# Reordered attention pipeline across the tensor, scalar, vector and GpSimd engines, with the value matmuls split into single calls and interleaved with the score matmuls

A Trainium2 kernel in raw Bass, reviewed for correctness before it was run.

## The reference

~~~python
import numpy as np
import jax
import jax.numpy as jnp
def _softmax(x, axis=-1):
    return jax.nn.softmax(x, axis=axis)
def _gelu(x):
    return jax.nn.gelu(x, approximate=True)
def _silu(x):
    return jax.nn.silu(x)
def _sigmoid(x):
    return jax.nn.sigmoid(x)
def _layernorm(x, axis=-1, eps=1e-05):
    m = jnp.mean(x, axis=axis, keepdims=True)
    v = jnp.var(x, axis=axis, keepdims=True)
    return (x - m) / jnp.sqrt(v + eps)
def _scatter_add(tgt, idx, src, axis=0):
    return tgt.at[idx].add(src)
def _segment_sum(src, seg, n):
    return jax.ops.segment_sum(src, seg, n)
kernel_name = 'mk_seq_preln_d1_jaxref_r8_1b57e4'
def setup_inputs(seed: int=0):
    np.random.seed(seed)
    _w = jnp.asarray
    def _L0_attn_setup():
        import jax, jax.numpy as jnp
        import numpy as np
        B, T, C, H = (4, 128, 128, 16)
        D = C // H
        def _expmap0_split(u):
            mink = -u[..., :1] ** 2 + jnp.sum(u[..., 1:] ** 2, axis=-1, keepdims=True)
            nomin = jnp.sqrt(jnp.maximum(mink, 1e-08))
            time = jnp.cosh(nomin)
            space = jnp.sinh(nomin) * u[..., 1:] / nomin
            return (time, space)
        key = jax.random.key(seed)
        ks = jax.random.split(key, 6)
        s = 1.0 / np.sqrt(C)
        return {'x': jax.random.normal(ks[0], (B, T, C), jnp.float32), 'W_qkv': jax.random.normal(ks[1], (C, 3 * C), jnp.float32) * s, 'b_qkv': jnp.zeros((3 * C,), jnp.float32), 'W_out': jax.random.normal(ks[2], (C, C), jnp.float32) * s, 'b_out': jnp.zeros((C,), jnp.float32), 'w_sur': jax.random.normal(ks[3], (C,), jnp.float32) * s, 'b_sur': jnp.zeros((), jnp.float32), 'threshold': jnp.float32(0.5)}
    _L0_attn_in = _L0_attn_setup()
    def _L0_ffn_setup():
        import jax, jax.numpy as jnp
        import numpy as np
        DIM = 128
        HIDDEN = 384
        SCALE = 1.0 / 127.0
        def _dequant(w_int, dtype):
            return w_int.astype(dtype) * jnp.asarray(SCALE, dtype)
        key = jax.random.key(seed)
        k_x, k_g, k_u, k_d = jax.random.split(key, 4)
        x = jax.random.normal(k_x, (4, 256, DIM), dtype=jnp.float32)
        w_gate = jax.random.randint(k_g, (HIDDEN, DIM), -127, 128, dtype=jnp.int32)
        w_up = jax.random.randint(k_u, (HIDDEN, DIM), -127, 128, dtype=jnp.int32)
        w_down = jax.random.randint(k_d, (DIM, HIDDEN), -127, 128, dtype=jnp.int32)
        return {'x': x, 'w_gate': w_gate, 'w_up': w_up, 'w_down': w_down}
    _L0_ffn_in = _L0_ffn_setup()
    _d = {'L0_attn_x': _L0_attn_in['x'], 'L0_attn_W_qkv': _L0_attn_in['W_qkv'], 'L0_attn_b_qkv': _L0_attn_in['b_qkv'], 'L0_attn_W_out': _L0_attn_in['W_out'], 'L0_attn_b_out': _L0_attn_in['b_out'], 'L0_attn_w_sur': _L0_attn_in['w_sur'], 'L0_attn_b_sur': _L0_attn_in['b_sur'], 'L0_attn_threshold': _L0_attn_in['threshold'], 'L0_ffn_w_gate': _L0_ffn_in['w_gate'], 'L0_ffn_w_up': _L0_ffn_in['w_up'], 'L0_ffn_w_down': _L0_ffn_in['w_down']}
    _x0 = _d['L0_attn_x']
    _d['L0_attn_x'] = jax.random.normal(jax.random.fold_in(jax.random.key(seed), 1), (2, 1024, 128), dtype=_x0.dtype)
    del _x0
    return _d
def reference(L0_attn_x, L0_attn_W_qkv, L0_attn_b_qkv, L0_attn_W_out, L0_attn_b_out, L0_attn_w_sur, L0_attn_b_sur, L0_attn_threshold, L0_ffn_w_gate, L0_ffn_w_up, L0_ffn_w_down):
    def _L0_attn_ref(x, W_qkv, b_qkv, W_out, b_out, w_sur, b_sur, threshold):
        import jax, jax.numpy as jnp
        import numpy as np
        B, T, C, H = (4, 128, 128, 16)
        D = C // H
        def _expmap0_split(u):
            mink = -u[..., :1] ** 2 + jnp.sum(u[..., 1:] ** 2, axis=-1, keepdims=True)
            nomin = jnp.sqrt(jnp.maximum(mink, 1e-08))
            time = jnp.cosh(nomin)
            space = jnp.sinh(nomin) * u[..., 1:] / nomin
            return (time, space)
        Bx, Tx, Cx = x.shape
        importance = jax.nn.sigmoid(jnp.einsum('btc,c->bt', x, w_sur) + b_sur)
        spikes = (importance > threshold).astype(x.dtype)
        spike_mask = spikes[:, None, :, None]
        qkv = x @ W_qkv + b_qkv
        qkv = qkv.reshape(Bx, Tx, 3, H, D).transpose(2, 0, 3, 1, 4)
        q, k, v = (qkv[0], qkv[1], qkv[2])
        tq, sq = _expmap0_split(q)
        tk, sk = _expmap0_split(k)
        neg_inner = jnp.einsum('bhie,bhje->bhij', tq, tk) - jnp.einsum('bhid,bhjd->bhij', sq, sk)
        dist = jnp.arccosh(jnp.maximum(neg_inner, 1.0 + 1e-07))
        scores = -dist ** 2 / np.sqrt(D)
        causal = jnp.tril(jnp.ones((Tx, Tx), dtype=bool))
        scores = jnp.where(causal[None, None], scores, -jnp.inf)
        attn = jax.nn.softmax(scores, axis=-1) * spike_mask
        y = jnp.einsum('bhij,bhjd->bhid', attn, v)
        y = y.transpose(0, 2, 1, 3).reshape(Bx, Tx, Cx)
        return y @ W_out + b_out
    def _L0_ffn_ref(x, w_gate, w_up, w_down):
        import jax, jax.numpy as jnp
        import numpy as np
        DIM = 128
        HIDDEN = 384
        SCALE = 1.0 / 127.0
        def _dequant(w_int, dtype):
            return w_int.astype(dtype) * jnp.asarray(SCALE, dtype)
        wg = _dequant(w_gate, x.dtype)
        wu = _dequant(w_up, x.dtype)
        wd = _dequant(w_down, x.dtype)
        gate = jnp.einsum('bsd,hd->bsh', x, wg)
        up = jnp.einsum('bsd,hd->bsh', x, wu)
        h = jax.nn.silu(gate) * up
        return jnp.einsum('bsh,dh->bsd', h, wd)
    x = L0_attn_x
    x = x + _L0_attn_ref(_layernorm(x, axis=-1), L0_attn_W_qkv, L0_attn_b_qkv, L0_attn_W_out, L0_attn_b_out, L0_attn_w_sur, L0_attn_b_sur, L0_attn_threshold)
    x = x + _L0_ffn_ref(_layernorm(x, axis=-1), L0_ffn_w_gate, L0_ffn_w_up, L0_ffn_w_down)
    return x
_drawn_inputs = setup_inputs
def setup_inputs(seed=0):
    import zlib
    import numpy as np
    out = dict(_drawn_inputs(seed))
    spreads = {'L0_attn_b_qkv': (0.0, 0.1), 'L0_attn_b_out': (0.0, 0.1)}
    factors = {}
    for name, (base, spread) in spreads.items():
        noise = np.random.default_rng([zlib.crc32(name.encode()), seed]).standard_normal(out[name].shape)
        drawn = base * np.exp(spread * noise) if base else spread * noise
        out[name] = jnp.asarray(drawn.astype(out[name].dtype))
    for name, factor in factors.items():
        out[name] = (out[name] * factor).astype(out[name].dtype)
    return out
~~~

## The kernel before

This version passed the check below.

~~~python
import numpy as np
import concourse.bass as bass
from concourse import mybir
from contextlib import ExitStack
fp32 = mybir.dt.float32
bf16 = mybir.dt.bfloat16
i32 = mybir.dt.int32
ALU = mybir.AluOpType
ACT = mybir.ActivationFunctionType
AX = mybir.AxisListType
P = 128
B, T, C, H, HID = 2, 1024, 128, 16, 384
D = C // H
NT = T // P
TT = B * NT
U = 4
G = B * H // U
QUADS = H // U
BANK = 512
OFF = [t * (t + 1) // 2 * P for t in range(NT + 1)]
FU = OFF[NT]
FB = FU + NT
ZW = FB + NT // 2
VW = D + 1
PARTS = 3
ROWS = 64
NZB, NTB = 2, 3
Z0, T0, O0, S0 = 0, NZB, NZB + NTB, NZB + NTB + 2
PIECES = [(t, c) for t in range(NT) for c in range(t // 4 + 1)]
NP = len(PIECES)
BINS = [[(0, 0)], [(0, 1), (0, 3)], [(0, 2), (1, 6)], [(1, 0)], [(1, 1)], [(1, 2)], [(1, 3)], [(1, 4)],
        [(1, 5), (1, 7)]]
NB = len(BINS)
def width(c, jt):
    return (4 * c + 4 - max(jt, 4 * c)) * P
PLACE = {blk: (k, sum(width(*b) for b in bin_[:i])) for k, bin_ in enumerate(BINS) for i, blk in enumerate(bin_)}
BATCH = [(0, 0), (1, 0), (1, 4)]
NSTK = 11 * 16
def unit(g, u):
    return g * U + u
def prev(g, h):
    return [(g, 0), (g, 1)] if h else [(g - 1, 2), (g - 1, 3)]
def prev2(g, h):
    return [(g - 1, 2 * h), (g - 1, 2 * h + 1)]
def after(g, h):
    return [(g + 1, 0), (g + 1, 1)] if h else [(g, 2), (g, 3)]
EPS_LN = 1e-5
ONE_EPS = float(np.float32(1.0 + 1e-7))
MASKED = 1e35
SIGMA = 2.0 ** 0.5
NW = 3 * C + 1
QKV_BANKS = (2, 3, 4, 7)
HB = HID // P
COSH = [1 / 2, 1 / 24, 1 / 720, 1 / 40320, 1 / 3628800]
SINH = [1 / 6, 1 / 120, 1 / 5040, 1 / 362880, 1 / 39916800]
def layer(nc, x, w_qkv, b_qkv, w_out, b_out, w_sur, b_sur, threshold, w_gate, w_up, w_down, out):
    with ExitStack() as ctx:
        def sb(name, shape, dt=fp32):
            return ctx.enter_context(nc.sbuf_tensor(name, shape, dt))
        def sem(name):
            return ctx.enter_context(nc.semaphore(name))
        parts = nc.dram_tensor("qk_parts", [2, B * H, PARTS * D, T], bf16, kind="Internal").ap()
        Z = sb("Z", [P, U, ZW])
        X = sb("X", [P, 2, FB])
        xres = sb("xres", [P, TT, C])
        Y = sb("Y", [P, TT, C])
        V9 = sb("V9", [P, G, NT * U * VW])
        Vg = sb("Vg", [P, NT, U, VW])
        PT = sb("PT", [P, 2, NB, BANK])
        Qs = sb("Qs", [P, 2, T], bf16)
        Ks = sb("Ks", [P, 2, T], bf16)
        Dg = sb("Dg", [P, 2, NT, P], bf16)
        yS = sb("yS", [P, 4, BANK])
        sel = sb("sel", [P, VW])
        W = sb("W", [P, NW])
        Wb = sb("Wb", [P, NW])
        Wo = sb("Wo", [P, C])
        bo = sb("bo", [P, C])
        thr = sb("thr", [P, 1])
        wT = sb("wT", [P, 3 * HB, P])
        ident = sb("ident", [P, P])
        identb = sb("identb", [P, P], bf16)
        nident = sb("nident", [P, P])
        onesb = sb("onesb", [P, P], bf16)
        maskb = sb("maskb", [P, P], bf16)
        epsln = sb("epsln", [P, 1])
        mhalf = sb("mhalf", [P, 1])
        phalf = sb("phalf", [P, 1])
        st6 = sb("st6", [P, TT, 6])
        mv = sb("mv", [P, TT, 2])
        sd = sb("sd", [P, TT])
        rstd = sb("rstd", [P, TT])
        sur = sb("sur", [P, TT])
        sg = sb("sg", [P, TT])
        spike = sb("spike", [P, G, NT])
        den = sb("den", [P, U, NT])
        PS = ctx.enter_context(nc.psum_tensor("PS", [P, 8, BANK], fp32))
        uq = X[:, 0, 0:TT * 2 * C].rearrange("p (t c) -> p t c", t=TT)
        usq = X[:, 1, 0:TT * 2 * C]
        wf = Y[:].rearrange("p t c -> p (t c)")[:, 0:3 * HB * P]
        xn = X[:, 1, 0:TT * C].rearrange("p (t c) -> p t c", t=TT)
        xnT = Z[:, 0, 0:TT * P]
        split = Z[:, 2:4, 0:PARTS * B * T // 2].bitcast(bf16).rearrange("p s (n t) -> p s n t", n=PARTS)
        small = [Z[:, 0, TT * P + 512 * i:TT * P + 512 * (i + 1)] for i in range(5)] + \
                [Z[:, 1, 512 * i:512 * (i + 1)] for i in range(9)]
        mk, mc, n0, rn, n2, ex, ei, ch, sh, co, p1, p2, cs, tmp = small
        msk = tmp.bitcast(i32)
        wint = PT[:, 1, :, :].rearrange("p k c -> p (k c)").bitcast(i32)[:, 0:3 * HB * P].rearrange(
            "p (a d) -> p a d", d=P)
        rem = PT[:, 0]
        x1 = Z[:, 0, 0:TT * C].rearrange("p (t c) -> p t c", t=TT)
        yT = Z[:, 1, 0:TT * P]
        xn2 = Z[:, 2, 0:TT * C].rearrange("p (t c) -> p t c", t=TT)
        xn2T = Z[:, 3, 0:TT * P]
        sil = X[:, 0, 0:2 * BANK].rearrange("p (n t) -> p n t", n=2)
        hT = X[:, 1, 0:2 * HB * BANK].rearrange("p (n a t) -> p n a t", n=2, a=HB)
        res = X[:, 0, 2 * BANK:6 * BANK].rearrange("p (n t c) -> p n t c", n=4, t=4)
        x_in = [sem(f"x_in{n}") for n in range(4)]
        w_in, wo_in, wi_in = sem("w_in"), sem("wo_in"), sem("wi_in")
        consts, wf_ready = sem("consts"), sem("wf_ready")
        dve_s, pool_s = sem("dve_s"), sem("pool_s")
        var_ready, sd_ready, xn_ready, tr_ready, tr_copied = (sem(n) for n in (
            "var_ready", "sd_ready", "xn_ready", "tr_ready", "tr_copied"))
        qkv_ready, qkv_used, usq_ready, mk_ready, root_ready, n2_ready, ex_ready, hat_ready = (sem(n) for n in (
            "qkv_ready", "qkv_used", "usq_ready", "mk_ready", "root_ready", "n2_ready", "ex_ready", "hat_ready"))
        sur_ready, sg_ready = sem("sur_ready"), sem("sg_ready")
        hatT_ready, h1_ready, r1_ready, h2_ready, h3_ready = (sem(n) for n in (
            "hatT_ready", "h1_ready", "r1_ready", "h2_ready", "h3_ready"))
        stored = sem("stored")
        stacks = [sem(f"stacks{u}") for u in range(U)]
        unit_in, half_summed = sem("unit_in"), sem("half_summed")
        z_ready, z_used, roots_ready, sum_ready, log_ready, sq_ready, diag_ready, v_ready = (sem(n) for n in (
            "z_ready", "z_used", "roots_ready", "sum_ready", "log_ready", "sq_ready", "diag_ready", "v_ready"))
        t_ready, p_ready, pv_done, o_saved, den_step, y_norm = (sem(n) for n in (
            "t_ready", "p_ready", "pv_done", "o_saved", "den_step", "y_norm"))
        e_yT, e_yTc, e_at, e_x1, e_var, e_sd, e_xn, e_xT, e_xTc, e_gu, e_sil, e_h, e_dn, e_res, e_out = (
            sem("e_" + n) for n in ("yT", "yTc", "at", "x1", "var", "sd", "xn", "xT", "xTc", "gu", "sil", "h",
                                    "dn", "res", "out"))
        block = ctx.enter_context(nc.Block())
        @block.sync
        def _(sp):
            xt = x.rearrange("b (t p) c -> p (b t) c", p=P)
            for n in range(4):
                sp.dma_start(xres[:, 4 * n:4 * n + 4, :], xt[:, 4 * n:4 * n + 4, :]).then_inc(x_in[n], 16)
            sp.dma_start(wint[:, 0:HB, :], w_gate.rearrange("(a p) d -> p a d", p=P)).then_inc(wi_in, 16)
            sp.dma_start(wint[:, HB:2 * HB, :], w_up.rearrange("(a p) d -> p a d", p=P)).then_inc(wi_in, 16)
            sp.dma_start(wint[:, 2 * HB:3 * HB, :], w_down.rearrange("d (a h) -> d a h", a=HB)).then_inc(wi_in, 16)
            for b in range(B):
                sp.wait_ge(h3_ready, 4 * (b + 1))
                for s in range(2):
                    for n in range(PARTS):
                        sp.dma_start(
                            parts[s, b * H:(b + 1) * H, n * D:(n + 1) * D, :],
                            split[:, s, n, b * T:(b + 1) * T]).then_inc(stored, 16)
            def load_stacks(n, u):
                r0, pr = ROWS * (u % 2), u // 2
                for first, reps, part in ((0, 3, 0), (24, 3, 1), (48, 2, 2)):
                    src = parts[0, bass.ds(n, 1), part * D:(part + 1) * D, :].rearrange("o d t -> (o d) t")
                    for rep in range(reps):
                        a = r0 + first + rep * D
                        sp.dma_start(Qs[a:a + D, pr, :], src).then_inc(stacks[u], 16)
                for first, rows in ((0, 24), (24, 24), (48, 16)):
                    src = parts[1, bass.ds(n, 1), 0:rows, :].rearrange("o d t -> (o d) t")
                    sp.dma_start(Ks[r0 + first:r0 + first + rows, pr, :], src).then_inc(stacks[u], 16)
            sp.wait_ge(stored, 16 * 2 * PARTS * B)
            for u in range(U):
                load_stacks(u, u)
            with sp.Fori(0, G - 1) as g:
                for u in range(U):
                    sp.wait_ge(z_ready, g * (U * NP) + (u + 1) * NP)
                    load_stacks(g * U + (U + u), u)
            ot = out.rearrange("b (t p) c -> p (b t) c", p=P)
            for n in range(4):
                sp.wait_ge(e_res, n + 1)
                sp.dma_start(ot[:, 4 * n:4 * n + 4, :], res[:, n]).then_inc(e_out, 16)
            sp.wait_ge(e_out, 64)
        @block.gpsimd
        def _(pool):
            nc.gpsimd.memset(ident[:], 0.0).then_inc(pool_s, 1)
            nc.gpsimd.memset(maskb[:], 0.0).then_inc(pool_s, 1)
            nc.gpsimd.memset(V9[:], 1.0).then_inc(consts, 1)
            nc.gpsimd.memset(onesb[:], 1.0).then_inc(consts, 1)
            pool.wait_ge(pool_s, 2)
            nc.gpsimd.affine_select(out=ident[:], in_=ident[:], compare_op=ALU.not_equal, fill=1.0, base=0,
                                    pattern=[[-1, P]], channel_multiplier=1).then_inc(pool_s, 1)
            nc.gpsimd.affine_select(out=maskb[:], in_=maskb[:], compare_op=ALU.is_ge, fill=MASKED, base=0,
                                    pattern=[[-1, P]], channel_multiplier=1).then_inc(consts, 1)
            pool.wait_ge(pool_s, 3)
            nc.gpsimd.tensor_copy(identb[:], ident[:]).then_inc(consts, 1)
            nc.gpsimd.tensor_scalar(nident[:], ident[:], -1.0, 0.0, ALU.mult, ALU.add).then_inc(consts, 1)
            pool.wait_ge(wi_in, 48)
            nc.gpsimd.tensor_scalar(wf, wint.rearrange("p a d -> p (a d)"),
                                    float(np.float32(1.0 / 127.0)), 0.0, ALU.mult, ALU.add).then_inc(wf_ready, 1)
            pool.wait_ge(qkv_used, TT)
            with pool.Fori(0, G) as g:
                for u in range(U):
                    if u == 2:
                        pool.wait_ge(y_norm, g + 1)
                        nc.gpsimd.tensor_copy(
                            Vg[:].rearrange("p t u w -> p (t u w)"),
                            V9[:].rearrange("p g w -> p (g w)")[:, bass.ds(g * (NT * U * VW), NT * U * VW)]
                        ).then_inc(v_ready, 1)
                    if u >= 2:
                        pool.wait_ge(t_ready, g * (U * NB) + NB * (u - 1))
                    pool.wait_ge(sq_ready, g * U + (u + 1))
                    nc.gpsimd.tensor_tensor(
                        Dg[:, u % 2], nident[:].unsqueeze(1).to_broadcast([P, NT, P]),
                        Z[:, u, FU:FB].unsqueeze(2).to_broadcast([P, NT, P]), ALU.mult).then_inc(diag_ready, 1)
        @block.scalar
        def _(act):
            act.dma_start(W[:, 0:3 * C], w_qkv).then_inc(w_in, 16)
            act.dma_start(W[:, 3 * C:NW], w_sur.unsqueeze(1)).then_inc(w_in, 16)
            act.dma_start(Wb[:, 0:3 * C], b_qkv.partition_broadcast(P)).then_inc(w_in, 16)
            act.dma_start(Wb[:, 3 * C:NW], b_sur.partition_broadcast(P)).then_inc(w_in, 16)
            act.dma_start(thr[:], threshold.partition_broadcast(P)).then_inc(w_in, 16)
            act.dma_start(Wo[:], w_out).then_inc(wo_in, 16)
            act.dma_start(bo[:], b_out.partition_broadcast(P)).then_inc(wo_in, 16)
            act.wait_ge(var_ready, 1)
            nc.scalar.activation(sd[:], mv[:, :, 1], ACT.Sqrt, bias=epsln[:]).then_inc(sd_ready, 1)
            for n in range(4):
                act.wait_ge(tr_ready, n + 1)
                nc.scalar.copy(xnT[:, n * BANK:(n + 1) * BANK], PS[:, n % 2, :]).then_inc(tr_copied, 1)
            for n in range(3):
                act.wait_ge(tr_ready, n + 5)
                nc.scalar.copy(wT[:, HB * n:HB * (n + 1), :].rearrange("p a d -> p (a d)"),
                               PS[:, n % 2, 0:HID]).then_inc(tr_copied, 1)
            for b in range(B):
                act.wait_ge(qkv_used, NT * (b + 1))
                w = NT * 2 * C
                nc.scalar.activation(usq[:, b * w:(b + 1) * w],
                                     uq[:, b * NT:(b + 1) * NT, :].rearrange("p t c -> p (t c)"),
                                     ACT.Square).then_inc(usq_ready, 1)
            act.wait_ge(mk_ready, 1)
            nc.scalar.activation(n0, mk, ACT.Sqrt).then_inc(root_ready, 1)
            act.wait_ge(n2_ready, 1)
            nc.scalar.activation(ex, n2, ACT.Exp, scale=0.5).then_inc(ex_ready, 1)
            act.wait_ge(sur_ready, 1)
            nc.scalar.activation(sg[:], sur[:], ACT.Exp, scale=-1.0).then_inc(sg_ready, 1)
            for k in range(8):
                n, s = k // 2, k % 2
                act.wait_ge(hatT_ready, k + 1)
                nc.scalar.copy(split[:, s, 0, n * BANK:(n + 1) * BANK], PS[:, k % 4, :]).then_inc(h1_ready, 1)
                act.wait_ge(r1_ready, k + 1)
                nc.scalar.copy(split[:, s, 1, n * BANK:(n + 1) * BANK], rem[:, k % 2, :]).then_inc(h2_ready, 1)
            def log(g, u):
                act.wait_ge(sum_ready, unit(g, u) + 1)
                nc.scalar.activation(Z[:, u, 0:FB], Z[:, u, 0:FB], ACT.Ln).then_inc(log_ready, 1)
            def roots(g, u):
                act.wait_ge(unit_in, unit(g, u) + 1)
                nc.scalar.activation(X[:, u % 2, :], Z[:, u, 0:FB], ACT.Sqrt, scale=0.5, bias=mhalf[:])
                nc.scalar.activation(Z[:, u, 0:FB], Z[:, u, 0:FB], ACT.Sqrt, scale=0.5, bias=phalf[:]
                                     ).then_inc(roots_ready, 1)
            def exps(g, u, first=False):
                for k in range(NB):
                    act.wait_ge(t_ready, unit(g, u) * NB + (k + 1))
                    if k in (0, 2, 3, 7) and not first:
                        act.wait_ge(pv_done, (unit(g, u) - 2) * 3 + {0: 1, 2: 3, 3: 2, 7: 3}[k])
                    nc.scalar.activation(PT[:, u % 2, k, :], PS[:, T0 + k % NTB, :], ACT.Exp,
                                         scale=-SIGMA).then_inc(p_ready, 1)
            def act_step(g, h, begin=False, first=False, end=False):
                if not end:
                    roots(g, 2 * h)
                    roots(g, 2 * h + 1)
                nc.scalar.preload_act_table_set("natural_log_exp_and_others")
                for e in range(2):
                    if not begin:
                        exps(*prev(g, h)[e], first=first)
                    if not end:
                        log(g, 2 * h + e)
            act_step(0, 0, begin=True)
            act_step(0, 1, first=True)
            with act.Fori(1, G) as g:
                act_step(g, 0)
                act_step(g, 1)
            act_step(G, 0, end=True)
            for n in range(4):
                act.wait_ge(e_yT, n + 1)
                nc.scalar.copy(yT[:, n * BANK:(n + 1) * BANK], PS[:, n % 2, :]).then_inc(e_yTc, 1)
            act.wait_ge(e_var, 1)
            nc.scalar.activation(sd[:], mv[:, :, 1], ACT.Sqrt, bias=epsln[:]).then_inc(e_sd, 1)
            for n in range(4):
                act.wait_ge(e_xT, n + 1)
                nc.scalar.copy(xn2T[:, n * BANK:(n + 1) * BANK], PS[:, n % 2, :]).then_inc(e_xTc, 1)
            for k in range(4 * HB):
                act.wait_ge(e_gu, k + 1)
                if k >= 2:
                    act.wait_ge(e_h, k - 1)
                nc.scalar.activation(sil[:, k % 2, :], PS[:, 2 + 2 * (k % 2), :], ACT.Silu).then_inc(e_sil, 1)
        @block.vector
        def _(dve):
            steps = [0]
            def step(ins):
                steps[0] += 1
                ins.then_inc(dve_s, 1)
                dve.wait_ge(dve_s, steps[0])
            nc.vector.memset(epsln[:], EPS_LN)
            nc.vector.memset(mhalf[:], -0.5)
            nc.vector.memset(phalf[:], 0.5)
            nc.vector.memset(PS[:, O0:O0 + 2, :], 0.0).then_inc(y_norm, 1)
            for t in range(TT):
                if t % 4 == 0:
                    dve.wait_ge(x_in[t // 4], 16)
                last = nc.vector.bn_stats(st6[:, t, :], xres[:, t, :])
            step(last)
            for t in range(TT):
                last = nc.vector.bn_aggr(mv[:, t, :], st6[:, t, :])
            last.then_inc(var_ready, 1)
            dve.wait_ge(sd_ready, 1)
            step(nc.vector.reciprocal(rstd[:], sd[:]))
            for t in range(TT):
                last = nc.vector.tensor_scalar(xn[:, t, :], xres[:, t, :], mv[:, t, 0:1], rstd[:, t:t + 1],
                                               ALU.subtract, ALU.mult).then_inc(xn_ready, 1)
            dve.wait_ge(w_in, 80)
            dve.wait_ge(consts, 5)
            for q in range(4):
                nc.vector.tensor_copy(sel[32 * q:32 * q + 32, :], ident[32 * q:32 * q + 32, 32 * q:32 * q + VW])
            v9 = V9[:].rearrange("p (b q) (t u w) -> p b q t u w", b=B, t=NT, u=U)
            for t in range(TT):
                pq = PS[:, QKV_BANKS[t % 4], :]
                dve.wait_ge(qkv_ready, t + 1)
                nc.vector.tensor_tensor(uq[:, t, :], pq[:, 0:2 * C], Wb[:, 0:2 * C], ALU.add)
                nc.vector.tensor_tensor(v9[:, t // NT, :, t % NT, :, 0:D],
                                        pq[:, 2 * C:3 * C].rearrange("p (q u d) -> p q u d", q=QUADS, u=U),
                                        Wb[:, 2 * C:3 * C].rearrange("p (q u d) -> p q u d", q=QUADS, u=U), ALU.add)
                nc.vector.tensor_tensor(sur[:, t:t + 1], pq[:, 3 * C:NW], Wb[:, 3 * C:NW],
                                        ALU.add).then_inc(qkv_used, 1)
            dve.wait_ge(wo_in, 32)
            nc.vector.tensor_tensor(xres[:], xres[:], bo[:].unsqueeze(1).to_broadcast([P, TT, C]),
                                    ALU.add).then_inc(sur_ready, 1)
            us = usq.rearrange("p (m d) -> p m d", d=D)
            dve.wait_ge(usq_ready, 2)
            step(nc.vector.tensor_reduce(mk, us[:, :, 1:D], AX.X, ALU.add))
            step(nc.vector.tensor_tensor(mk, mk, us[:, :, 0], ALU.subtract))
            nc.vector.tensor_scalar(mk, mk, 1e-8, None, ALU.max).then_inc(mk_ready, 1)
            dve.wait_ge(mk_ready, 1)
            step(nc.vector.tensor_scalar(mc, mk, 1.0, None, ALU.min))
            for dst, cf in ((p1, COSH), (p2, SINH)):
                step(nc.vector.tensor_scalar(dst, mc, cf[-1], None, ALU.mult))
                for c in cf[-2::-1]:
                    step(nc.vector.scalar_tensor_tensor(dst, dst, c, mc, ALU.add, ALU.mult))
                step(nc.vector.tensor_scalar(dst, dst, 1.0, None, ALU.add))
            dve.wait_ge(root_ready, 1)
            step(nc.vector.reciprocal(rn, n0))
            step(nc.vector.tensor_tensor(rn, rn, mk, ALU.mult))
            nc.vector.tensor_tensor(n2, rn, n0, ALU.add).then_inc(n2_ready, 1)
            dve.wait_ge(n2_ready, 1)
            step(nc.vector.reciprocal(rn, n2))
            dve.wait_ge(ex_ready, 1)
            step(nc.vector.reciprocal(ei, ex))
            step(nc.vector.tensor_tensor(sh, ex, ei, ALU.subtract))
            step(nc.vector.tensor_tensor(co, sh, rn, ALU.mult))
            step(nc.vector.tensor_tensor(ch, ex, ei, ALU.add))
            step(nc.vector.tensor_scalar(cs, ch, 0.5, None, ALU.mult))
            step(nc.vector.tensor_scalar(msk, mk, 1.0, None, ALU.is_lt))
            step(nc.vector.copy_predicated(co, msk, p2))
            step(nc.vector.copy_predicated(cs, msk, p1))
            coq = co.rearrange("p (t s h) -> p t s h", t=TT, s=2)[:, :, 0, :]
            step(nc.vector.tensor_scalar(coq, coq, -1.0, None, ALU.mult))
            um = uq.rearrange("p t c -> p (t c)").rearrange("p (m d) -> p m d", d=D)
            for n in range(4):
                m = slice(128 * n, 128 * (n + 1))
                nc.vector.tensor_tensor(um[:, m, 1:D], um[:, m, 1:D],
                                        co[:, m].unsqueeze(2).to_broadcast([P, 128, D - 1]), ALU.mult)
                nc.vector.tensor_copy(um[:, m, 0], cs[:, m]).then_inc(hat_ready, 1)
            for k in range(8):
                n, s = k // 2, k % 2
                cols = slice(n * BANK, (n + 1) * BANK)
                dve.wait_ge(h1_ready, k + 1)
                nc.vector.tensor_tensor(rem[:, k % 2, :], PS[:, k % 4, :], split[:, s, 0, cols],
                                        ALU.subtract).then_inc(r1_ready, 1)
                dve.wait_ge(h2_ready, k + 1)
                dve.wait_ge(r1_ready, k + 1)
                nc.vector.tensor_tensor(split[:, s, 2, cols], rem[:, k % 2, :], split[:, s, 1, cols],
                                        ALU.subtract).then_inc(h3_ready, 1)
            dve.wait_ge(sg_ready, 1)
            step(nc.vector.tensor_scalar(sg[:], sg[:], 1.0, None, ALU.add))
            step(nc.vector.reciprocal(sg[:], sg[:]))
            for b in range(B):
                step(nc.vector.tensor_scalar(
                    spike[:, b * QUADS:(b + 1) * QUADS, :],
                    sg[:, b * NT:(b + 1) * NT].unsqueeze(1).to_broadcast([P, QUADS, NT]),
                    thr[:], None, ALU.is_gt))
            def clamp(g, u, i):
                t, c = PIECES[i]
                w = min((t + 1) * P - c * BANK, BANK)
                own, col = OFF[t] + c * BANK, FU + t + c * NT // 2
                if t < 4:
                    col = FU + t
                dve.wait_ge(z_ready, g * (U * NP) + (u * NP + i + 1))
                nc.vector.tensor_scalar(Z[:, u, own:own + w], PS[:, Z0 + i % NZB, 0:w], ONE_EPS, None, ALU.max,
                                        ALU.min, accum_out=Z[:, u, col:col + 1]).then_inc(z_used, 1)
                if i == NP - 1:
                    dve.wait_ge(z_used, g * (U * NP) + (u + 1) * NP)
                    nc.vector.tensor_tensor(Z[:, u, FU + 4:FB], Z[:, u, FU + 4:FB], Z[:, u, FB:ZW],
                                            ALU.min).then_inc(unit_in, 1)
            def add_roots(g, u):
                dve.wait_ge(roots_ready, g * U + (u + 1))
                nc.vector.tensor_tensor(Z[:, u, 0:FB], Z[:, u, 0:FB], X[:, u % 2, :], ALU.add).then_inc(sum_ready, 1)
            def square(g, u):
                dve.wait_ge(log_ready, g * U + (u + 1))
                nc.vector.tensor_tensor(Z[:, u, 0:FB], Z[:, u, 0:FB], Z[:, u, 0:FB], ALU.mult).then_inc(sq_ready, 1)
            def save(g, u):
                for c in range(2):
                    dve.wait_ge(pv_done, unit(g, u) * 3 + (1, 3)[c])
                    if not (isinstance(g, int) and unit(g, u) < 2):
                        dve.wait_ge(half_summed, (unit(g, u) - 2) * 2 + (c + 1))
                    nc.vector.tensor_copy(yS[:, (2 * u + c) % 4, :], PS[:, O0 + c, :]).then_inc(o_saved, 1)
            def clamps(g, u, first=False):
                if not first:
                    dve.wait_ge(t_ready, (unit(g, u) - U + 1) * NB)
                for i in range(NP):
                    clamp(g, u, i)
            def normalise(g):
                yt = PS[:, S0, 0:U * NT * VW].rearrange("p (u t w) -> p u t w", u=U, t=NT)
                dve.wait_ge(half_summed, unit(g, U) * 2)
                nc.vector.reciprocal(den[:], yt[:, :, :, D]).then_inc(den_step, 1)
                dve.wait_ge(den_step, 2 * g + 1)
                nc.vector.tensor_tensor(
                    den[:], den[:],
                    spike[:].rearrange("p g t -> p (g t)")[:, bass.ds(g * NT, NT)].unsqueeze(1).to_broadcast([P, U, NT]),
                    ALU.mult).then_inc(den_step, 1)
                dve.wait_ge(den_step, 2 * g + 2)
                yg = Y[:].rearrange("p (b t) (q u d) -> p b q u t d", b=B, q=QUADS, u=U)
                nc.vector.tensor_tensor(
                    yg[:, bass.ds(g // QUADS, 1), bass.ds(g % QUADS, 1), :, :, :].rearrange("p b q u t d -> p (b q u) t d"),
                    yt[:, :, :, 0:D], den[:].unsqueeze(3).to_broadcast([P, U, NT, D]), ALU.mult).then_inc(y_norm, 1)
            def dve_step(g, h, begin=False, first=False, last=False, end=False):
                if begin:
                    clamps(g, 0, first=True)
                if not end:
                    clamps(g, 2 * h + 1, first=first)
                if not begin and not (end and h):
                    square(*prev(g, h)[0])
                if not first:
                    save(*prev2(g, h)[0])
                if not begin and not (end and h):
                    square(*prev(g, h)[1])
                if not end:
                    add_roots(g, 2 * h)
                if not first:
                    save(*prev2(g, h)[1])
                if not end:
                    add_roots(g, 2 * h + 1)
                if not last:
                    clamps(*after(g, h)[0], first=first and not h)
                if h and not first:
                    normalise(g - 1)
            dve_step(0, 0, begin=True, first=True)
            dve_step(0, 1, first=True)
            dve_step(1, 0)
            dve_step(1, 1)
            with dve.Fori(2, G - 1) as g:
                dve_step(g, 0)
                dve_step(g, 1)
            dve_step(G - 1, 0)
            dve_step(G - 1, 1, last=True)
            dve_step(G, 0, last=True, end=True)
            dve_step(G, 1, last=True, end=True)
            for n in range(4):
                dve.wait_ge(e_at, n + 1)
                nc.vector.tensor_tensor(x1[:, 4 * n:4 * n + 4, :].rearrange("p t c -> p (t c)"), PS[:, 2 + n, :],
                                        xres[:, 4 * n:4 * n + 4, :].rearrange("p t c -> p (t c)"),
                                        ALU.add).then_inc(e_x1, 1)
            dve.wait_ge(e_x1, 4)
            for t in range(TT):
                last = nc.vector.bn_stats(st6[:, t, :], x1[:, t, :])
            step(last)
            for t in range(TT):
                last = nc.vector.bn_aggr(mv[:, t, :], st6[:, t, :])
            last.then_inc(e_var, 1)
            dve.wait_ge(e_sd, 1)
            step(nc.vector.reciprocal(rstd[:], sd[:]))
            for t in range(TT):
                nc.vector.tensor_scalar(xn2[:, t, :], x1[:, t, :], mv[:, t, 0:1], rstd[:, t:t + 1],
                                        ALU.subtract, ALU.mult).then_inc(e_xn, 1)
            def ffn_out(n):
                dve.wait_ge(e_dn, n + 1)
                nc.vector.tensor_tensor(res[:, n].rearrange("p t c -> p (t c)"), PS[:, 6 + n % 2, :],
                                        x1[:, 4 * n:4 * n + 4, :].rearrange("p t c -> p (t c)"),
                                        ALU.add).then_inc(e_res, 1)
            for n in range(4):
                for a in range(HB):
                    k = n * HB + a
                    dve.wait_ge(e_sil, k + 1)
                    if n >= 2 and a == 0:
                        dve.wait_ge(e_dn, n - 1)
                    nc.vector.tensor_tensor(hT[:, n % 2, a, :], sil[:, k % 2, :], PS[:, 3 + 2 * (k % 2), :],
                                            ALU.mult).then_inc(e_h, 1)
                if n >= 1:
                    ffn_out(n - 1)
            ffn_out(3)
        @block.tensor
        def _(pe):
            mm = nc.tensor.matmul
            def transposes(bank, srcs):
                for i, src in enumerate(srcs):
                    last = nc.tensor.transpose(PS[:, bank, i * P:(i + 1) * P], src, ident[:])
                return last
            pe.wait_ge(consts, 5)
            for n in range(4):
                pe.wait_ge(xn_ready, 4 * n + 4)
                if n >= 2:
                    pe.wait_ge(tr_copied, n - 1)
                transposes(n % 2, [xn[:, 4 * n + i, :] for i in range(4)]).then_inc(tr_ready, 1)
            pe.wait_ge(w_in, 80)
            for t in range(TT):
                pe.wait_ge(tr_copied, t // 4 + 1)
                if t >= 4:
                    pe.wait_ge(qkv_used, t - 3)
                mm(PS[:, QKV_BANKS[t % 4], 0:NW], xnT[:, t * P:(t + 1) * P], W[:], start=True, stop=True
                   ).then_inc(qkv_ready, 1)
            pe.wait_ge(wf_ready, 1)
            for n in range(3):
                pe.wait_ge(tr_copied, n + 3)
                transposes(n % 2, [wf[:, (HB * n + a) * P:(HB * n + a + 1) * P] for a in range(HB)]
                           ).then_inc(tr_ready, 1)
            pe.wait_ge(tr_copied, 7)
            for k in range(8):
                n, s = k // 2, k % 2
                pe.wait_ge(hat_ready, n + 1)
                if k >= 4:
                    pe.wait_ge(r1_ready, k - 3)
                transposes(k % 4, [uq[:, 4 * n + i, s * C:(s + 1) * C] for i in range(4)]).then_inc(hatT_ready, 1)
            def scores(g, u, i, first=False):
                (t, c), e, pr, bank = PIECES[i], ROWS * (u % 2), u // 2, Z0 + i % NZB
                w = min((t + 1) * P - c * BANK, BANK)
                if i == 0:
                    pe.wait_ge(stacks[u], g * NSTK + NSTK)
                if not (first and u * NP + i < NZB):
                    pe.wait_ge(z_used, g * (U * NP) + (u * NP + i + 1 - NZB))
                last = mm(PS[:, bank, 0:w], Qs[e:e + ROWS, pr, t * P:(t + 1) * P],
                          Ks[e:e + ROWS, pr, c * BANK:c * BANK + w], start=True, stop=True)
                if c == t // 4:
                    last = mm(PS[:, bank, w - P:w], identb[:], maskb[:], start=False, stop=True,
                              skip_group_check=True)
                last.then_inc(z_ready, 1)
            def transposed(g, u, k, first=False):
                bank = T0 + k % NTB
                if k == 0:
                    pe.wait_ge(sq_ready, unit(g, u) + 1)
                if not (first and k < NTB):
                    pe.wait_ge(p_ready, unit(g, u) * NB + (k + 1 - NTB))
                o = 0
                for c, jt in BINS[k]:
                    for t in range(max(jt, 4 * c), 4 * c + 4):
                        mm(PS[:, bank, o:o + P], Z[:, u, OFF[t] + jt * P:OFF[t] + (jt + 1) * P], ident[:],
                           is_transpose=True, start=(o == 0), stop=True, skip_group_check=True)
                        o += P
                if k == 0:
                    pe.wait_ge(diag_ready, unit(g, u) + 1)
                o = 0
                for c, jt in BINS[k]:
                    w = width(c, jt)
                    last = mm(PS[:, bank, o:o + w], onesb[:], Dg[:, u % 2, max(jt, 4 * c):4 * c + 4, :],
                              start=False, stop=True, skip_group_check=True)
                    o += w
                last.then_inc(t_ready, 1)
            def values(g, u, first=False):
                if u == 0:
                    pe.wait_ge(v_ready, g + 1)
                pe.wait_ge(p_ready, (unit(g, u) + 1) * NB)
                for c, j0 in BATCH:
                    if j0 == 0 and not first:
                        pe.wait_ge(o_saved, unit(g, u) * 2 - 1 + c)
                    for jt in range(j0, j0 + 4):
                        k, o = PLACE[c, jt]
                        w, q = width(c, jt), 32 * (jt % 4)
                        last = mm(PS[q:q + VW, O0 + c, BANK - w:BANK], Vg[:, jt, u, :], PT[:, u % 2, k, o:o + w],
                                  start=(jt < 4), stop=True, skip_group_check=True)
                    last.then_inc(pv_done, 1)
            def summed(g, u):
                if u == 0:
                    pe.wait_ge(y_norm, g + 1)
                for t in range(NT):
                    if t % 4 == 0:
                        pe.wait_ge(o_saved, unit(g, u) * 2 + (t // 4 + 1))
                    i = u * NT + t
                    last = mm(PS[:, S0, i * VW:(i + 1) * VW], yS[:, (2 * u + t // 4) % 4, (t % 4) * P:(t % 4 + 1) * P],
                              sel[:], start=True, stop=True)
                    if t % 4 == 3:
                        last.then_inc(half_summed, 1)
            def pe_step(g, h, begin=False, first=False, last=False, end=False):
                def ahead(e, lo, hi):
                    if not last:
                        for i in range(lo, hi):
                            scores(*after(g, h)[e], i)
                if begin:
                    for u in range(2):
                        for i in range(NP):
                            scores(g, u, i, first=True)
                    ahead(0, 0, NP)
                    ahead(1, 0, NP)
                    return
                if not first:
                    values(*prev2(g, h)[0], first=isinstance(g, int) and (g, h) == (1, 0))
                if end and h:
                    summed(*prev2(g, h)[0])
                    values(*prev2(g, h)[1])
                    summed(*prev2(g, h)[1])
                    return
                bins = [(*prev(g, h)[e], k) for e in range(2) for k in range(NB)]
                for n in range(NTB):
                    transposed(*bins[n], first=first)
                if not first:
                    values(*prev2(g, h)[1])
                    summed(*prev2(g, h)[0])
                for n, (gp, up, k) in enumerate(bins):
                    pe.wait_ge(p_ready, unit(gp, up) * NB + (k + 1))
                    if n + NTB < len(bins):
                        transposed(*bins[n + NTB])
                    if n == NB - 1:
                        if not first:
                            summed(*prev2(g, h)[1])
                        ahead(0, 0, 8)
                    if NB <= n < NB + 4:
                        ahead(0, 8 + n - NB, 9 + n - NB)
                ahead(1, 0, NP)
            pe_step(0, 0, begin=True)
            pe_step(0, 1, first=True)
            pe_step(1, 0)
            pe_step(1, 1)
            with pe.Fori(2, G - 1) as g:
                pe_step(g, 0)
                pe_step(g, 1)
            pe_step(G - 1, 0)
            pe_step(G - 1, 1, last=True)
            pe_step(G, 0, last=True, end=True)
            pe_step(G, 1, last=True, end=True)
            pe.wait_ge(y_norm, G + 1)
            for n in range(4):
                if n >= 2:
                    pe.wait_ge(e_yTc, n - 1)
                transposes(n % 2, [Y[:, 4 * n + i, :] for i in range(4)]
                           ).then_inc(e_yT, 1)
            for n in range(4):
                pe.wait_ge(e_yTc, n + 1)
                for i in range(4):
                    t = 4 * n + i
                    last = mm(PS[:, 2 + n, i * P:(i + 1) * P], yT[:, t * P:(t + 1) * P], Wo[:], start=True, stop=True)
                last.then_inc(e_at, 1)
            for n in range(4):
                pe.wait_ge(e_xn, 4 * n + 4)
                if n >= 2:
                    pe.wait_ge(e_xTc, n - 1)
                transposes(n % 2, [xn2[:, 4 * n + i, :] for i in range(4)]).then_inc(e_xT, 1)
            def down(n):
                pe.wait_ge(e_h, HB * (n + 1))
                if n >= 2:
                    pe.wait_ge(e_res, n - 1)
                for i in range(4):
                    for a in range(HB):
                        last = mm(PS[:, 6 + n % 2, i * P:(i + 1) * P], hT[:, n % 2, a, i * P:(i + 1) * P],
                                  wT[:, 2 * HB + a, :], start=(a == 0), stop=(a == HB - 1))
                last.then_inc(e_dn, 1)
            for n in range(4):
                pe.wait_ge(e_xTc, n + 1)
                for a in range(HB):
                    k = n * HB + a
                    if k >= 2:
                        pe.wait_ge(e_h, k - 1)
                    cols = slice(n * BANK, (n + 1) * BANK)
                    mm(PS[:, 2 + 2 * (k % 2), :], wT[:, a, :], xn2T[:, cols], start=True, stop=True)
                    mm(PS[:, 3 + 2 * (k % 2), :], wT[:, HB + a, :], xn2T[:, cols], start=True, stop=True
                       ).then_inc(e_gu, 1)
                if n >= 1:
                    down(n - 1)
            down(3)
_INS = ['L0_attn_x', 'L0_attn_W_qkv', 'L0_attn_b_qkv', 'L0_attn_W_out', 'L0_attn_b_out', 'L0_attn_w_sur',
        'L0_attn_b_sur', 'L0_attn_threshold', 'L0_ffn_w_gate', 'L0_ffn_w_up', 'L0_ffn_w_down']
def kernel(**inputs):
    import numpy as _np
    import concourse.bacc as _bacc
    from concourse import mybir as _mybir
    from concourse.bass_utils import run_bass_kernel_spmd as _run
    nc = _bacc.Bacc("TRN2", target_bir_lowering=False, num_devices=1)
    arrays, args = {}, []
    for name in _INS:
        a = _np.ascontiguousarray(inputs[name])
        if a.ndim == 0:
            a = a.reshape(1)
        arrays[f"in_{name}"] = a
        args.append(nc.dram_tensor(f"in_{name}", a.shape, _mybir.dt.from_np(a.dtype), kind="ExternalInput").ap())
    args.append(nc.dram_tensor("out_0", (B, T, C), _mybir.dt.float32, kind="ExternalOutput").ap())
    layer(nc, *args)
    r = _run(nc, [arrays], core_ids=[0])
    return r.results[0]["out_0"]
~~~

## The change

The change reschedules the software pipeline over attention units so that TensorE has independent work while ScalarE runs the exponentials. Value matmuls become individually callable through `VALUES`, and some are interleaved with a later unit's score matmuls. Logs, squares, saves and normalisation move to the points where their inputs are ready. GpSimd's reload of `Vg` now waits on the value matmuls that read it, not on the normalisation, and group 0 is peeled so that the later groups can carry a full wait on `Dg` reuse.

~~~diff
--- before.py
+++ after.py
@@ -33,9 +33,9 @@
 NB = len(BINS)
 def width(c, jt):
     return (4 * c + 4 - max(jt, 4 * c)) * P
 PLACE = {blk: (k, sum(width(*b) for b in bin_[:i])) for k, bin_ in enumerate(BINS) for i, blk in enumerate(bin_)}
-BATCH = [(0, 0), (1, 0), (1, 4)]
+VALUES = [(0, j) for j in range(4)] + [(1, j) for j in range(8)]
 NSTK = 11 * 16
 def unit(g, u):
     return g * U + u
 def prev(g, h):
@@ -191,22 +191,26 @@
             pool.wait_ge(wi_in, 48)
             nc.gpsimd.tensor_scalar(wf, wint.rearrange("p a d -> p (a d)"),
                                     float(np.float32(1.0 / 127.0)), 0.0, ALU.mult, ALU.add).then_inc(wf_ready, 1)
             pool.wait_ge(qkv_used, TT)
-            with pool.Fori(0, G) as g:
+            def pool_group(g, first=False):
                 for u in range(U):
                     if u == 2:
-                        pool.wait_ge(y_norm, g + 1)
+                        if not first:
+                            pool.wait_ge(pv_done, unit(g, 0) * 3)
                         nc.gpsimd.tensor_copy(
                             Vg[:].rearrange("p t u w -> p (t u w)"),
                             V9[:].rearrange("p g w -> p (g w)")[:, bass.ds(g * (NT * U * VW), NT * U * VW)]
                         ).then_inc(v_ready, 1)
-                    if u >= 2:
-                        pool.wait_ge(t_ready, g * (U * NB) + NB * (u - 1))
-                    pool.wait_ge(sq_ready, g * U + (u + 1))
+                    if u >= 2 or not first:
+                        pool.wait_ge(t_ready, (unit(g, u) - 1) * NB)
+                    pool.wait_ge(sq_ready, unit(g, u) + 1)
                     nc.gpsimd.tensor_tensor(
                         Dg[:, u % 2], nident[:].unsqueeze(1).to_broadcast([P, NT, P]),
                         Z[:, u, FU:FB].unsqueeze(2).to_broadcast([P, NT, P]), ALU.mult).then_inc(diag_ready, 1)
+            pool_group(0, first=True)
+            with pool.Fori(1, G) as g:
+                pool_group(g)
         @block.scalar
         def _(act):
             act.dma_start(W[:, 0:3 * C], w_qkv).then_inc(w_in, 16)
             act.dma_start(W[:, 3 * C:NW], w_sur.unsqueeze(1)).then_inc(w_in, 16)
@@ -261,13 +265,15 @@
                 if not end:
                     roots(g, 2 * h)
                     roots(g, 2 * h + 1)
                 nc.scalar.preload_act_table_set("natural_log_exp_and_others")
-                for e in range(2):
-                    if not begin:
-                        exps(*prev(g, h)[e], first=first)
-                    if not end:
-                        log(g, 2 * h + e)
+                if not begin:
+                    exps(*prev(g, h)[0], first=first)
+                if not end:
+                    log(g, 2 * h)
+                    log(g, 2 * h + 1)
+                if not begin:
+                    exps(*prev(g, h)[1], first=first)
             act_step(0, 0, begin=True)
             act_step(0, 1, first=True)
             with act.Fori(1, G) as g:
                 act_step(g, 0)
@@ -429,23 +435,22 @@
                     clamps(g, 0, first=True)
                 if not end:
                     clamps(g, 2 * h + 1, first=first)
                 if not begin and not (end and h):
-                    square(*prev(g, h)[0])
-                if not first:
-                    save(*prev2(g, h)[0])
-                if not begin and not (end and h):
                     square(*prev(g, h)[1])
-                if not end:
-                    add_roots(g, 2 * h)
                 if not first:
                     save(*prev2(g, h)[1])
                 if not end:
+                    add_roots(g, 2 * h)
                     add_roots(g, 2 * h + 1)
+                if h and not first:
+                    normalise(g - 1)
                 if not last:
                     clamps(*after(g, h)[0], first=first and not h)
-                if h and not first:
-                    normalise(g - 1)
+                if not end:
+                    square(g, 2 * h)
+                if not begin and not (end and h):
+                    save(*prev(g, h)[0])
             dve_step(0, 0, begin=True, first=True)
             dve_step(0, 1, first=True)
             dve_step(1, 0)
             dve_step(1, 1)
@@ -554,21 +559,23 @@
                     last = mm(PS[:, bank, o:o + w], onesb[:], Dg[:, u % 2, max(jt, 4 * c):4 * c + 4, :],
                               start=False, stop=True, skip_group_check=True)
                     o += w
                 last.then_inc(t_ready, 1)
-            def values(g, u, first=False):
-                if u == 0:
-                    pe.wait_ge(v_ready, g + 1)
-                pe.wait_ge(p_ready, (unit(g, u) + 1) * NB)
-                for c, j0 in BATCH:
-                    if j0 == 0 and not first:
+            def values(g, u, lo, hi, first=False):
+                for i in range(lo, hi):
+                    c, jt = VALUES[i]
+                    if i == 0:
+                        if u == 0:
+                            pe.wait_ge(v_ready, g + 1)
+                        pe.wait_ge(p_ready, (unit(g, u) + 1) * NB)
+                    if jt == 0 and not first:
                         pe.wait_ge(o_saved, unit(g, u) * 2 - 1 + c)
-                    for jt in range(j0, j0 + 4):
-                        k, o = PLACE[c, jt]
-                        w, q = width(c, jt), 32 * (jt % 4)
-                        last = mm(PS[q:q + VW, O0 + c, BANK - w:BANK], Vg[:, jt, u, :], PT[:, u % 2, k, o:o + w],
-                                  start=(jt < 4), stop=True, skip_group_check=True)
-                    last.then_inc(pv_done, 1)
+                    k, o = PLACE[c, jt]
+                    w, q = width(c, jt), 32 * (jt % 4)
+                    last = mm(PS[q:q + VW, O0 + c, BANK - w:BANK], Vg[:, jt, u, :], PT[:, u % 2, k, o:o + w],
+                              start=(jt < 4), stop=True, skip_group_check=True)
+                    if jt % 4 == 3:
+                        last.then_inc(pv_done, 1)
             def summed(g, u):
                 if u == 0:
                     pe.wait_ge(y_norm, g + 1)
                 for t in range(NT):
@@ -579,48 +586,38 @@
                               sel[:], start=True, stop=True)
                     if t % 4 == 3:
                         last.then_inc(half_summed, 1)
             def pe_step(g, h, begin=False, first=False, last=False, end=False):
-                def ahead(e, lo, hi):
+                if begin:
+                    for i in range(NP):
+                        scores(g, 0, i, first=True)
+                for i in range(NP):
+                    if not end:
+                        scores(g, 2 * h + 1, i, first=begin)
+                if not first:
+                    values(*prev2(g, h)[1], 0, 12)
+                    summed(*prev2(g, h)[0])
+                if not begin and not (end and h):
+                    for k in range(NTB):
+                        transposed(*prev(g, h)[0], k, first=first)
+                if not first:
+                    summed(*prev2(g, h)[1])
+                if not begin and not (end and h):
+                    for k in range(NTB, NB):
+                        transposed(*prev(g, h)[0], k)
+                    for k in range(NTB):
+                        transposed(*prev(g, h)[1], k)
+                for i in range(NP):
                     if not last:
-                        for i in range(lo, hi):
-                            scores(*after(g, h)[e], i)
-                if begin:
-                    for u in range(2):
-                        for i in range(NP):
-                            scores(g, u, i, first=True)
-                    ahead(0, 0, NP)
-                    ahead(1, 0, NP)
-                    return
-                if not first:
-                    values(*prev2(g, h)[0], first=isinstance(g, int) and (g, h) == (1, 0))
-                if end and h:
-                    summed(*prev2(g, h)[0])
-                    values(*prev2(g, h)[1])
-                    summed(*prev2(g, h)[1])
-                    return
-                bins = [(*prev(g, h)[e], k) for e in range(2) for k in range(NB)]
-                for n in range(NTB):
-                    transposed(*bins[n], first=first)
-                if not first:
-                    values(*prev2(g, h)[1])
-                    summed(*prev2(g, h)[0])
-                for n, (gp, up, k) in enumerate(bins):
-                    pe.wait_ge(p_ready, unit(gp, up) * NB + (k + 1))
-                    if n + NTB < len(bins):
-                        transposed(*bins[n + NTB])
-                    if n == NB - 1:
-                        if not first:
-                            summed(*prev2(g, h)[1])
-                        ahead(0, 0, 8)
-                    if NB <= n < NB + 4:
-                        ahead(0, 8 + n - NB, 9 + n - NB)
-                ahead(1, 0, NP)
-            pe_step(0, 0, begin=True)
+                        scores(*after(g, h)[0], i)
+                    if not begin and not (end and h):
+                        values(*prev(g, h)[0], i, i + 1, first=first)
+                if not begin and not (end and h):
+                    for k in range(NTB, NB):
+                        transposed(*prev(g, h)[1], k)
+            pe_step(0, 0, begin=True, first=True)
             pe_step(0, 1, first=True)
-            pe_step(1, 0)
-            pe_step(1, 1)
-            with pe.Fori(2, G - 1) as g:
+            with pe.Fori(1, G - 1) as g:
                 pe_step(g, 0)
                 pe_step(g, 1)
             pe_step(G - 1, 0)
             pe_step(G - 1, 1, last=True)
~~~

## The check

The check is the build for the chip, then a run in the instruction-level simulator with its race detector on. The run must end, and the outputs must be finite and agree with the reference within bounds. The ways it can end:

A. it passes
B. a data race: two accesses to the same memory (SBUF, PSUM or DRAM) that nothing orders, a PSUM bank conflict among them
C. a semaphore race: a wait that different increments can meet, or an increment or clear that is not ordered with a wait and can change what the wait sees
D. deadlock or hang: instructions wait on each other for ever, whether the build finds the cycle, the simulator stops, or the run times out
E. NaN or inf turns up in an output or on the way
F. wrong values: finite, but they differ from the reference by more than the check allows
G. a read of memory that was never written or still holds another tile's data, or an access out of bounds
H. the build refuses the kernel: no space, an operand or instruction that the hardware rules do not allow, or a check of the builder such as low-precision accumulation
I. the chip stops the program with an error

## The review, before the run

Notation: step s = (g,h) handles units 2s and 2s+1. `prev` is 2s-2 and 2s-1, `prev2` is 2s-4 and 2s-3, and `after[0]` is 2s+2.

**Sequence and counts.** Every counting semaphore assumes units in order.
- PE scores: the first step gives units 0, 1, 2; step s then gives 2s+1 and 2s+2.
- PE values: 2s-3, then 2s-2. Transposes: 2s-2, then 2s-1. Summed: 2s-4, then 2s-3.
- DVE squares: 2s-1, then 2s. Saves: 2s-3, then 2s-2.
- The tail steps at G finish units 30 and 31. Final counts are `pv_done` 96, `half_summed` 64 and `y_norm` 9, which meets `pe.wait_ge(y_norm, G + 1)`.

**Deadlock, steady step s.**
- `clamps(2s+1)` needs all bins of unit 2s-3, which PE finished at the end of step s-1.
- `values(2s-3)` needs `o_saved` from save 2s-4. DVE issues that save at the end of its step s-1.
- `transposed(2s-2)` needs square 2s-2, also from DVE step s-1. Its diagonal needs `t_ready` of (2s-3)*9, that is units up to 2s-4, already done.
- `normalise(g - 1)` now precedes the clamps of 2s+2. Its last input, `summed(2s-3)`, needs only save 2s-3, which is earlier on DVE, and the first three transposes of 2s-2.
- `clamps(2s+2)` needs every bin of 2s-2. Their exponentials come right after both `roots`, and the `pv_done` values they wait on belong to unit 2s-4.
- The logs follow those exponentials and need only `add_roots`. `square(2s)` follows the logs. No cycle.

**First and last trips.**
- In step (0,1), `clamps(1,0)` waits for `t_ready` 9, and all nine bins of unit 0 precede scores (1,0) on PE.
- `values(0,0)` skips the `o_saved` wait. `save` skips `half_summed` for units 0 and 1.
- PE's loop now starts at g=1. `values(0,1)` there waits for `o_saved` 1 and 2, which save (0,0) supplies.
- In the end step, `values(7,2)` waits for 59 and 60, supplied by save (7,1).

**`Vg`, the place deserving the least trust.** The old `y_norm` wait is gone. The new `pool.wait_ge(pv_done, unit(g, 0) * 3)` is 12g, exactly the last batch of unit (g-1,3), the final reader. `values(g,0)` waits `v_ready` g+1. GpSimd must first build diagonals 4g and 4g+1. Those need squares finished before that `values` call and bins of units up to 4g-1, all issued earlier on PE.

**`y_norm` and the O banks.** The removed wait also ordered the initial memset of banks 5 and 6. The memset still precedes `qkv_used` and `sq_ready` in DVE order, and PE waits on both.

**`Dg`.** Unit n waits `t_ready` (n-1)*9, so unit n-2, the last user of that half, is done. The first two units skip the wait correctly.

**`PT`.** The `VALUES` order equals the old `BATCH` order, and `pv_done` still fires at jt 3, 3 and 7. The thresholds `{0: 1, 2: 3, 3: 2, 7: 3}` remain right.

**PSUM banks.**
- Z banks (0, 1) are guarded by `z_used`, T banks (2 to 4) by `p_ready`, O banks (5, 6) by `o_saved`, and S bank 7 by `y_norm` for the next group.
- Interleaving scores with values crosses banks only. The Trainium skill's PSUM page limits the clearing by a starting matmul to its own bank and quadrants, so the running sums in 5 and 6 survive.

**`X`, `Z`, `yS`.**
- `roots(2s+2)` follows `log(2s+1)`, so both halves of `X` have been read.
- `Z` slots are rewritten only after `t_ready`, which covers the GpSimd reader through `diag_ready`.
- `yS` is reused only after the matching `half_summed`.

**Build and numerics.** `bass.ds` with an integer is already used elsewhere, and every call matches the new signatures. The arithmetic, flags and extents are unchanged, and each T bin fills all 512 columns before `exps` reads it.

Chances: A 89%, B 4%, C 1%, D 3%, E 0.5%, F 1%, G 0.5%, H 0.7%, I 0.3%.

Forecast: A

## The result

The version passed the check.

## Why

Write s = 2g + h for a step, which takes the roots and logs of units 2s and 2s+1. The change reorders work within the engines' queues, so the risk is a cycle of waits, or a buffer refilled too early. The passing run shows neither happened. The slips below were not run.

**Scores interleaved with values.** On PE, `scores(*after(g, h)[0], i)` for unit 2s+2 alternates with `values(*prev(g, h)[0], i, i + 1, first=first)` for unit 2s-2. On the vector engine, the clamps of 2s+2 stand before `save(*prev(g, h)[0])`. That order is needed.

- PE's score i = 2 waits for `z_used` to reach 12*(2s+2) + 1, which is the first clamp of that unit.
- The first half of the save waits for a `pv_done` that PE posts after value index 3, later in its queue.
- With the save ahead of the clamps, PE would wait at score 2 for a clamp, and the vector engine would wait in the save for value 3. That is a deadlock.

The loop also relies on `VALUES` and `PIECES` both having 12 entries. `range(NP)` then covers every value matmul once.

**`Vg` refill.** `pool.wait_ge(pv_done, unit(g, 0) * 3)` is 12g, the last batch of unit 4g-1. PE runs `values(4g-1)` near the start of step (g,1) and `values(4g)` in that step's interleaved loop, behind `pe.wait_ge(v_ready, g + 1)`. The copy falls between them.

- Three counts more would make GpSimd wait for `values(4g)`, which waits for this copy.
- Three fewer would let the copy overwrite `Vg` while unit 4g-1 is still being read.

The next diagonal, unit 4g+2, sits behind this copy on GpSimd. PE first needs it in step (g+1,0), so no cycle forms.

**`Dg`.** `pool.wait_ge(t_ready, (unit(g, u) - 1) * NB)` clears the half last used by unit n-2. For u below 2 the order already followed from another chain: `sq_ready` of units 4g and 4g+1 comes after clamps that waited on the same or a later `t_ready`. The new waits make it direct.

**T and O banks.** PE no longer waits for `p_ready` once per bin in `pe_step`. The wait inside `transposed` remains, `unit(g, u) * NB + (k + 1 - NTB)`. NB = 9 is a multiple of NTB = 3, so bin k and the bin three before it share a bank across unit boundaries too. The O banks are refilled only after `pe.wait_ge(o_saved, unit(g, u) * 2 - 1 + c)`, which names the same half of the previous unit.

**Split accumulation.** Score matmuls now run between value matmuls of one sum. They write banks 0 and 1, while the sums are in banks 5 and 6. The PSUM page of the Trainium skill limits what a starting matmul clears to its own bank and the quadrants written. A score bank equal to O0 or O0 + 1 would have lost partial sums.

**Ends of the pipeline.** `values(0,0)` skips its `o_saved` wait through `first`, and the save of units 0 and 1 skips `half_summed`. The two G steps finish units 30 and 31 and bring `y_norm` to 9, which PE's closing wait expects.

**Initial memset.** GpSimd's group 0 no longer waits for `y_norm`. The first value matmul is ordered after `nc.vector.memset(PS[:, O0:O0 + 2, :], 0.0)` only through later vector instructions whose semaphores are waited on. The detector accepted this.

The run does not show which of the remaining waits are load-bearing, since it had all of them in place. It gives no timing, so any speed gain is open.

## On a chip

Speed on a chip, and agreement there with the reference, are not shown by any run above; the chip's tables for `Exp`, `Ln` and `Sqrt` have error budgets of their own (ScalarE page of the Trainium skill). The order between the early PSUM memset and the first value matmul has no direct semaphore and rests on the vector queue finishing in order; no run above tests that on a chip.

## The review in hindsight

The forecast was right. The deciding step was renaming the work by step number and writing, for PE and the vector engine, which units each step handles. After that, each wait could be compared with the queue position of its producer, as with `clamps(2s+2)` needing the bins of 2s-2. The review also noticed that removing the `y_norm` wait dropped the direct order on the O-bank memset, and found another path.

Two edges were left unworked. The deadlock section does not walk the interleaved loop of scores 2s+2 and values 2s-2 against the new place of `save(*prev(g, h)[0])`, which is the tightest place in the change: it holds because the clamps come first on the vector engine. The `Vg` paragraph checks what comes before the copy on GpSimd, but not diagonal 4g+2, which is queued behind it. Both close from the printed code.

## What to carry to other kernels

When a change interleaves two streams on one engine, place the consumers' queue order beside it: no item of the interleave may depend on a consumer that another engine has queued behind a wait for that item or a later one. When a wait is swapped for one that is met earlier, compute its count for a general trip, check that it names the last reader of the buffer, and check that it does not include a reader that needs the refill. Also ask what else the removed wait ordered, such as a first-use memset, and find the path that still orders it. A starting matmul interleaved into an open accumulation must write another bank or other quadrants.
